# A change to a kernel

A Trainium2 kernel in raw Bass. Each change is traced through the code before it is run; then its result is given, and at the end why.

## The inputs

From the reference program:

~~~python
kernel_name = 'mk_perceiver_d1_seqx_r4_8a0a61'
~~~

The reference program's inputs, by name, type and shape:

~~~text
x: float32 [8, 64, 256]
ctx_1024: float32 [8, 1024, 256]
L0_xattn_Wq: float32 [256, 256]
L0_xattn_Wkv: float32 [32, 256]
L0_xattn_Wc: float32 [256, 256]
L0_attn_wq: float32 [1024, 256]
L0_attn_wk: float32 [1024, 256]
L0_attn_wv: float32 [1024, 256]
L0_attn_wo: float32 [256, 1024]
L0_ffn_rW1: float32 [128, 256]
L0_ffn_rb1: float32 [128]
L0_ffn_ln_g: float32 [128]
L0_ffn_ln_b: float32 [128]
L0_ffn_rW2: float32 [8, 128]
L0_ffn_rb2: float32 [8]
L0_ffn_qW: float32 [8, 256, 256]
L0_ffn_qb: float32 [8, 256]
L0_ffn_kW: float32 [8, 256, 256]
L0_ffn_kb: float32 [8, 256]
L0_ffn_vW: float32 [8, 256, 256]
L0_ffn_vb: float32 [8, 256]
L0_ffn_oW: float32 [8, 256, 256]
L0_ffn_ob: float32 [8, 256]
~~~

## The kernel

This version passes the check below. Parts that the changes do not touch are left out, as marked.

~~~python
from contextlib import ExitStack
import concourse.bass as bass
from concourse import mybir
F32 = mybir.dt.float32
U32 = mybir.dt.uint32
ALU = mybir.AluOpType
ACT = mybir.ActivationFunctionType
AX = mybir.AxisListType
P = 128
EPS = 1e-5
NORM_GROUPS = [(0, 1, 2, 3), (0, 1), (2, 3), (0, 1), (2, 3), (0, 1, 2, 3)]
class Tile:
    def __init__(self, c, i=None, first=0):
        self.c, self.i = c, i
        self.n = first + c if i is None else 8 * i + (first + c)
        self.two = c % 2
        self.t = c % 4
        self.weights = (c // 4) % 2
        self.expert = c // 4 if i is None else 2 * i + c // 4
    def count(self, per_tile, extra=0):
        return self.n * per_tile + extra
def wait(eng, sem, value):
    if isinstance(value, int) and value <= 0:
        return
    eng.wait_ge(sem, value)
# ... lines 26 to 28 left out
def build(nc, A):
    x_d, out_d = A["x"], A["out"]
    NT, D, H = 4, 256, 16
    B, L, M = A["ctxT"].shape[0], 64, A["ctxT"].shape[3]
    NE = A["w_qkv"].shape[0]
    C = D // P
    HP = H // 2
    CORE0 = NT
    LAST = NT * NE
    ctx = ExitStack()
    with ctx:
        def sb(name, shape, dt=F32):
# ... lines 41 to 49 stand in the diff
        pair_mask = const[:, 136:138]
        causal = const[:, 138:202]
        iota = const[:, 202:210]
        minus_half = const[:, 210:214]
        row_base = sb("row_base", [P, NT], U32)
        xres = sb("xres", [P, NT, D])
        xn = sb("xn", [P, NT, D])
        xnT = sb("xnT", [P, C, NT * P])
# ... lines 58 to 62 left out
        q2T = big[:, 0:8 * 512].rearrange("p (h n) -> p h n", h=HP)
        k2blk = big[:, 4096:12288].rearrange("p (h b j k) -> p h b j k", h=HP, b=B, j=2)
        v2 = big[:, 12288:16384].rearrange("p (b h d) -> p b h d", b=B, h=HP)
        w1q = sb("w1q", [P, C, D])
        w1kv = sb("w1kv", [P, C, 32])
        w1kr = sb("w1kr", [P, C, 8, 16])
# ... lines 69 to 72 left out
        rows = sb("rows", [P, NT], U32)
        mem = sb("mem", [P, NT, D])
        memT = sb("memT", [P, 2, C, P])
        w2q = sb("w2q", [P, C, 1024])
        w2k = sb("w2k", [P, C, 1024])
        w2v = sb("w2v", [P, C, 1024])
        w2o = sb("w2o", [P, HP, D])
        O2T = sb("O2T", [P, 2, HP, P])
# ... lines 81 to 86 left out
        hid = sb("hid", [P, NT, P])
# ... lines 88 to 103 left out
        qkT = sb("qkT", [P, 2, 2 * C, P])
# ... lines 105 to 111 left out
        recip = sb("recip", [P, 2, H])
# ... lines 113 to 117 left out
        ld_mem = [sem(f"ld_mem{t}") for t in range(NT)]
# ... lines 119 to 124 left out
        ln_done = sem("ln_done")
        xT_made, xT_copied = sem("xT_made"), sem("xT_copied")
        x_added = sem("x_added")
        q1_made, q1_copied = sem("q1_made"), sem("q1_copied")
        match_made, match_max, match_read = sem("match_made"), sem("match_max"), sem("match_read")
        rows_ready = sem("rows_ready")
        memT_made, memT_copied = sem("memT_made"), sem("memT_copied")
        kv1_made, k1_copied, v1_copied = sem("kv1_made"), sem("k1_copied"), sem("v1_copied")
# ... lines 133 to 137 left out
        sub_done = sem("sub_done")
        exp_done = sem("exp_done")
        sum_done = sem("sum_done")
        recip_done, r_ready = sem("recip_done"), sem("r_ready")
        p_ready = sem("p_ready")
# ... lines 143 to 149 stand in the diff
        o2_made, o2_act, o2_dve = sem("o2_made"), sem("o2_act"), sem("o2_dve")
        y2_made = sem("y2_made")
        h_made, hT_made, hT_copied, l_made = sem("h_made"), sem("hT_made"), sem("hT_copied"), sem("l_made")
        r_chain, r_exp_in, r_exp = sem("r_chain"), sem("r_exp_in"), sem("r_exp")
        h_ready, hid_normed = sem("h_ready"), sem("hid_normed")
        gates_ready, gT_made, gT_copied = sem("gates_ready"), sem("gT_made"), sem("gT_copied")
        y_all = sem("y_all")
        final_ready = sem("final_ready")
        def k_of(T, shared):
# ... lines 159 to 164 stand in the diff
            sp.dma_start(xres[:, :, :], x_d.rearrange("(t p) d -> p t d", p=P)).then_inc(ld["x"], 16)
            sp.dma_start(const[:, :], A["const"]).then_inc(ld["const"], 16)
# ... lines 167 to 172 stand in the diff
                    sp.dma_start(w1c[:, :, :], A["w1c"]).then_inc(ld["w1"], 16)
            for t, (name, dst) in enumerate((("w2q", w2q), ("w2k", w2k), ("w2v", w2v), ("w2o", w2o))):
                sp.wait_ge(ld_mem[t], 16)
                sp.dma_start(dst[:, :, :], A[name]).then_inc(ld[name], 16)
            sp.dma_start(rw1[:, :, :], A["rw1"]).then_inc(ld["router"], 16)
            sp.dma_start(rw2[:, :], A["rw2"]).then_inc(ld["router"], 16)
            for dst, name in ((rb1, "rb1"), (lng, "ln_g"), (lnb, "ln_b"), (rb2, "rb2")):
                sp.dma_start(dst[:, :], A[name].partition_broadcast(P)).then_inc(ld["router"], 16)
            sp.dma_start(ob[:, :], A["ob"]).then_inc(ld["ob"], 16)
            def load_expert(e, par, before):
                wait(sp, qk_made, 4 * before)
                wait(sp, v_made, 4 * before)
                sp.dma_start(wqkv[:, par, :], row_of(A["w_qkv"], e)).then_inc(ld_wqkv[par], 16)
                wait(sp, v_copied, 4 * before)
                sp.dma_start(vb[:, par, :], row_of(A["vb"], e).unsqueeze(0).partition_broadcast(P)).then_inc(ld_vb[par], 16)
# ... lines 188 to 202 left out
        def _(pe):
            mm = nc.tensor.matmul
# ... lines 205 to 215 left out
            def core_transposes(T):
                pe.wait_ge(p_ready, T.count(1, 1))
                for half in range(2):
                    wait(pe, pT_copied, T.count(2, half - 1))
                    for j in range(4):
                        p = 4 * half + j
                        last = nc.tensor.transpose(
                            bank[2 + half][:, j * P:(j + 1) * P],
                            E[:, T.two, 2 * p:2 * p + 2].rearrange("p h k -> p (h k)"), ident)
                    last.then_inc(pT_made, 1)
            def core_heads(T, v_sem, v_count):
                pe.wait_ge(pT_copied, T.count(2, 2))
                pe.wait_ge(v_sem, v_count)
                wait(pe, o_copied, T.count(1))
                for p in range(HP):
                    c, q = p // 4, 32 * (p % 4)
                    for b in range(2):
                        last = mm(bank[4][q:q + 32, c * P + 64 * b:c * P + 64 * b + 64], vblk[:, T.two, b, p, :],
# ... lines 234 to 248 stand in the diff
                    last = mm(bank[4 + m][:, :], w1q[:, c, m * P:(m + 1) * P], xnT[:, c, :],
                              start=(c == 0), stop=(c == C - 1))
                last.then_inc(q1_made, 1)
# ... lines 252 to 291 stand in the diff
                for c in range(C):
# ... lines 293 to 349 stand in the diff
                        for b in range(2):
                            last = mm(bank[half][64 * b:64 * b + 64, j * P:(j + 1) * P],
                                      q2T[:, 4 * half + j, t * P + 64 * b:t * P + 64 * b + 64],
                                      k2blk[:, 4 * half + j, 2 * t + b].rearrange("p j k -> p (j k)"),
                                      start=True, stop=True)
                    last.then_inc(s2_made, 1)
            def transposes2(t):
                pe.wait_ge(s2_p, t + 1)
                for half in range(2):
                    wait(pe, pT2_copied, 2 * t + half - 1)
                    for j in range(4):
                        p = 4 * half + j
                        last = nc.tensor.transpose(bank[2 + half][:, j * P:(j + 1) * P],
                                                   E[:, t % 2, 2 * p:2 * p + 2].rearrange("p h k -> p (h k)"), ident)
# ... lines 364 to 376 stand in the diff
                last.then_inc(o2_made, 1)
            def y2(t):
                pe.wait_ge(o2_act, 2 * t + 2)
                pe.wait_ge(o2_dve, 2 * t + 2)
                if t == 0:
                    pe.wait_ge(ld["w2o"], 16)
                for p in range(HP):
# ... lines 384 to 404 stand in the diff
                    last = mm(bank[4][:, t * P:(t + 1) * P], xnT[:, c, t * P:(t + 1) * P], rw1[:, c, :],
                              start=(c == 0), stop=(c == C - 1))
            last.then_inc(h_made, 1)
            def qk(T):
                if T.t == 0:
                    pe.wait_ge(ld_wqkv[T.weights], 16 * (T.c // 8 + 1) if T.i is None else 16 * T.i + 16 * (T.c // 8 + 1))
                wait(pe, qk_copied, T.n - CORE0)
# ... lines 412 to 417 left out
            def v(T):
                wait(pe, o_copied, T.n - 1)
# ... lines 420 to 441 left out
            def step(k, i=None, bounds=(0, LAST)):
# ... lines 443 to 455 left out
                if there(k - 2):
                    made = Tile(k, i, CORE0).n - CORE0
# ... lines 458 to 485 left out
        def _(act):
            def copy(dst, src):
                return nc.scalar.activation(dst, src, ACT.Copy)
            def act_kblk(T, k_sem, k_count, shared):
                act.wait_ge(k_sem, k_count)
                wait(act, s_made, T.count(2, -2))
                for h in range(8 - ACT_HEADS, 8):
                    last = nc.scalar.activation(kblk[:, T.two, :, :, h, :], k_of(T, shared), ACT.Copy,
                                                scale=head_mask[:, h:h + 1])
                last.then_inc(kblk_act, 1)
            def core_exp(T):
                for c in range(2):
                    act.wait_ge(sub_done, T.count(2, c + 1))
                    part = E[:, T.two, 8 * c:8 * c + 8].rearrange("p h k -> p (h k)")
                    nc.scalar.activation(part, part, ACT.Exp).then_inc(exp_done, 1)
            def core_copy_pT(T):
                wait(act, o_made, T.count(1, -1))
                for half in range(2):
                    act.wait_ge(pT_made, T.count(2, half + 1))
                    copy(PT[:, T.two, 4 * half:4 * half + 4].rearrange("p h q -> p (h q)"),
                         bank[2 + half][:, :]).then_inc(pT_copied, 1)
            def core_copy_o(T):
# ... lines 508 to 556 stand in the diff
                    part = E[:, t % 2, 8 * half:8 * half + 8].rearrange("p h k -> p (h k)")
                    nc.scalar.activation(part, part, ACT.Exp).then_inc(s2_exp, 1)
            def copy_pT2(t):
                wait(act, o2_made, 2 * (t - 1))
                for half in range(2):
# ... lines 562 to 581 stand in the diff
                wait(act, kblk_dve, T.count(1, -1))
                for j in range(2 * C):
                    last = nc.scalar.activation(qkT[:, T.two, j, :], bank[5][:, j * P:(j + 1) * P], ACT.Identity,
                                                bias=wqkv[:, T.weights, 3 * C * D + j:3 * C * D + j + 1])
                last.then_inc(qk_copied, 1)
            def step(k, i=None):
                def there(s):
                    return i is not None or 0 <= s < LAST
# ... lines 590 to 614 left out
        def _(pool):
            nc.gpsimd.memset(vblk[:, :, :, :, :], 0.0).then_inc(vblk_zero, 1)
            def root(group):
                ts = NORM_GROUPS[group]
                sl = slice(ts[0], ts[-1] + 1)
                pool.wait_ge(ln_mom, sum(len(g) for g in NORM_GROUPS[:group + 1]))
                nc.gpsimd.tensor_scalar(rstd[:, sl], moments[:, sl, 1], EPS, None, ALU.add).then_inc(ln_eps, 1)
                pool.wait_ge(ln_eps, group + 1)
                nc.gpsimd.tensor_tensor(rstd[:, sl], rstd[:, sl], minus_half[:, 0:len(ts)], ALU.pow)\
                  .then_inc(ln_rstd, 1)
            def scale(two, r, r_sem, r_count, done):
                pool.wait_ge(r_sem, r_count)
                nc.gpsimd.tensor_tensor(E[:, two], E[:, two], r[:, two, :].unsqueeze(2).to_broadcast([P, H, L]),
                                        ALU.mult).then_inc(done, 1)
            pool.wait_ge(ld["const"], 32)
            root(0)
# ... lines 631 to 646 stand in the diff
            root(3)
            root(4)
            def step(k, i=None):
                def there(s):
                    return i is not None or 0 <= s < LAST
# ... lines 652 to 663 left out
        @block.vector
        def _(dve):
# ... lines 666 to 680 stand in the diff
                dve.wait_ge(k_sem, k_count)
                wait(dve, s_made, T.count(2, -2))
                for h in range(8 - ACT_HEADS):
                    last = ve.tensor_scalar(kblk[:, T.two, :, :, h, :], k_of(T, shared), head_mask[:, h:h + 1], None,
                                            ALU.mult)
                last.then_inc(kblk_dve, 1)
            def core_softmax(T):
                for c in range(2):
                    dve.wait_ge(s_made, T.count(2, c + 1))
                    ve.tensor_reduce(mx[:, T.two, 8 * c:8 * c + 8], bank[c][:, :].rearrange("p (h k) -> p h k", h=8),
                                     AX.X, ALU.max).then_inc(max_done, 1)
                wait(dve, pT_made, T.count(2, -2))
                for c in range(2):
                    dve.wait_ge(max_done, T.count(2, c + 1))
                    ve.tensor_tensor(E[:, T.two, 8 * c:8 * c + 8], bank[c][:, :].rearrange("p (h k) -> p h k", h=8),
                                     bc(mx[:, T.two, 8 * c:8 * c + 8], L), ALU.subtract).then_inc(sub_done, 1)
            def core_sum(T, gated):
                wait(dve, p_ready, T.count(1, -1))
                for c in range(2):
                    dve.wait_ge(exp_done, T.count(2, c + 1))
                    ve.tensor_reduce(ssum[:, T.two, 8 * c:8 * c + 8], E[:, T.two, 8 * c:8 * c + 8], AX.X, ALU.add)\
                      .then_inc(sum_done, 1)
                dve.wait_ge(sum_done, T.count(2, 2))
                ve.reciprocal(recip[:, T.two], ssum[:, T.two]).then_inc(recip_done, 1)
                if gated:
                    dve.wait_ge(recip_done, T.count(1, 1))
                    e = T.expert
# ... lines 708 to 717 stand in the diff
                dve.wait_ge(match_read, t + 1)
                ve.tensor_tensor(rows[:, t:t + 1], top8i[:, t, 0:1], row_base[:, t:t + 1], ALU.add)\
                  .then_inc(rows_ready, 1)
            def copy_v1(t):
                dve.wait_ge(k1_copied, t + 1)
                wait(dve, o_made, t - 1)
                for h2 in range(2):
                    r = slice(64 * h2, 64 * h2 + 64)
# ... lines 726 to 780 stand in the diff
                    ve.tensor_reduce(mx[:, t % 2, hs], E[:, t % 2, hs], AX.X, ALU.max).then_inc(s2_max, 1)
                for half in range(2):
# ... lines 783 to 786 left out
            def sum2(t):
                wait(dve, s2_p, t - 1)
                for half in range(2):
                    hs = slice(8 * half, 8 * half + 8)
                    dve.wait_ge(s2_exp, 2 * t + half + 1)
# ... lines 792 to 817 stand in the diff
                ins.then_inc(r_chain, 1)
                dve.wait_ge(r_chain, links[0])
            dve.wait_ge(h_made, 1)
# ... lines 821 to 827 stand in the diff
              .then_inc(h_ready, 1)
            dve.wait_ge(l_made, 1)
            l_ps = bank[1][:, 0:NT * NE].rearrange("p (t e) -> p t e", t=NT)
            link(ve.tensor_tensor(logit[:, :, :], l_ps, rb2[:, :].unsqueeze(1).to_broadcast([P, NT, NE]), ALU.add))
# ... lines 832 to 886 left out
def kernel(**inputs):
# ... lines 888 to 894 left out
    x, ctx = g["x"], g["ctx_1024"]
# ... lines 896 to 922 left out
        packs.append(np.concatenate(parts, axis=1))
# ... lines 924 to 933 left out
    ], axis=1).astype(np.float32)
# ... lines 935 to 945 left out
~~~

## The check

Each version is built for the chip and then run in the instruction-level simulator with its race detector on. The run must end, and the outputs must be finite and agree with the reference within bounds. A version can fail by a data race, a semaphore race, a deadlock, NaN or inf, wrong values, a read of memory that it has not written, or a refusal by the build. The simulator fills memory that was never written with NaN and refuses most reads of bytes that still belong to an earlier tile.

## Change 1, to the kernel above

~~~diff
--- before.py
+++ after.py
@@ -41,9 +41,11 @@
             return ctx.enter_context(nc.sbuf_tensor(name, shape, dt))
         def sem(name):
             return ctx.enter_context(nc.semaphore(name))
-        bank = [ctx.enter_context(nc.psum_tensor(f"bank{i}", [P, 512], F32)) for i in range(6)]
-        match_banks = ctx.enter_context(nc.psum_tensor("bank67", [P, 1024], F32))
-        bank += [match_banks[:, 0:512], match_banks[:, 512:1024]]
+        pair_of_banks = [ctx.enter_context(nc.psum_tensor(f"banks{2 * i}{2 * i + 1}", [P, 1024], F32)) for i in range(4)]
+        bank = [pair_of_banks[i // 2][:, 512 * (i % 2):512 * (i % 2) + 512] for i in range(8)]
+        MATCH_PAIR = (3, 0, 1, 3)
+        KV_BANK = (5, 4, 5, 5)
+        PROJECTED = 12
         const = sb("const", [P, A["const"].shape[1]])
         ident = const[:, 0:128]
         head_mask = const[:, 128:136]
@@ -143,7 +145,8 @@
         pT_made, pT_copied = sem("pT_made"), sem("pT_copied")
         o_made, o_copied = sem("o_made"), sem("o_copied")
         y_made = sem("y_made")
-        p2_made, p2_act, p2_dve = sem("p2_made"), sem("p2_act"), sem("p2_dve")
+        p2_even, p2_odd = sem("p2_even"), sem("p2_odd")
+        p2_act, p2_dve = sem("p2_act"), sem("p2_dve")
         s2_made, s2_masked, s2_max, s2_sub, s2_exp, s2_sum, s2_recip, s2_p = (
             sem(f"s2_{n}") for n in ("made", "masked", "max", "sub", "exp", "sum", "recip", "p"))
         pT2_made, pT2_copied = sem("pT2_made"), sem("pT2_copied")
@@ -159,6 +162,15 @@
             if shared:
                 return qkT[:, T.two, C, :].rearrange("p (b k) -> p b k", b=2).unsqueeze(1).to_broadcast([P, C, 2, L])
             return qkT[:, T.two, C:2 * C].rearrange("p c (b k) -> p c b k", b=2)
+        def copied(n, source, copy, masked):
+            pair, j = n // PROJECTED, n % PROJECTED
+            if j >= HP:
+                return copy(v2[:, 4 * pair + j - HP].rearrange("p h d -> p (h d)"), source[:, :])
+            copy(q2T[:, j, D * pair:D * pair + D], source[:, 0:D])
+            for h2 in range(2):
+                last = masked(k2blk[:, j, 4 * pair:4 * pair + 4, h2, :], source[:, D:2 * D].rearrange("p (b k) -> p b k", b=4),
+                              pair_mask[:, h2:h2 + 1])
+            return last
         block = ctx.enter_context(nc.Block())
         @block.sync
         def _(sp):
@@ -167,6 +179,8 @@
             sp.dma_start(row_base[:, :], A["row_base"]).then_inc(ld["const"], 16)
             sp.dma_start(w1q[:, :, :], A["w1q"]).then_inc(ld["w1"], 16)
             for b in range(B):
+                if b == 6:
+                    sp.wait_ge(rows_ready, 1)
                 sp.dma_start(ctxT[:, b], A["ctxT"][b]).then_inc(ld_ctx[b], 16)
                 if b == 0:
                     sp.dma_start(w1kv[:, :, :], A["w1kv"]).then_inc(ld["w1"], 16)
@@ -234,15 +248,17 @@
                                   PT[:, T.two, p, 64 * b:64 * b + 64], start=True, stop=True,
                                   tile_position=(0, q))
                 last.then_inc(o_made, 1)
-            def transpose_xn(first):
-                for t in range(NT):
-                    pe.wait_ge(ln_done, first + t + 1)
+            def transpose_xn(norm, pair, into):
+                for t in (2 * pair, 2 * pair + 1):
+                    pe.wait_ge(ln_done, NT * norm + t + 1)
                     for c in range(C):
-                        last = nc.tensor.transpose(bank[t][:, c * P:(c + 1) * P], xn[:, t, c * P:(c + 1) * P], ident)
-                    last.then_inc(xT_made, 1)
+                        j = C * (t % 2) + c
+                        last = nc.tensor.transpose(into[:, j * P:(j + 1) * P], xn[:, t, c * P:(c + 1) * P], ident)
+                last.then_inc(xT_made, 1)
             pe.wait_ge(ld["const"], 32)
-            transpose_xn(0)
-            pe.wait_ge(xT_copied, NT)
+            for pair in range(2):
+                transpose_xn(0, pair, bank[pair])
+            pe.wait_ge(xT_copied, 2)
             pe.wait_ge(ld["w1"], 48)
             for m in range(C):
                 for c in range(C):
@@ -252,40 +268,48 @@
             pe.wait_ge(q1_copied, C)
             pe.wait_ge(w1kr_ready, 1)
             def match(t):
-                wait(pe, match_read, t)
+                if t == NT - 1:
+                    pe.wait_ge(match_read, 1)
                 for b in range(2):
                     pe.wait_ge(ld_ctx[2 * t + b], 16)
                 for half in range(M // 512):
                     for b in range(2):
                         for c in range(C):
-                            last = mm(bank[6 + half][64 * b:64 * b + 64, :],
+                            last = mm(bank[2 * MATCH_PAIR[t] + half][64 * b:64 * b + 64, :],
                                       q1T[:, c, t * P + 64 * b:t * P + 64 * b + 64],
                                       ctxT[:, 2 * t + b, c, half * 512:(half + 1) * 512],
                                       start=(c == 0), stop=(c == C - 1))
                 last.then_inc(match_made, 1)
             def mem_transposes(t):
                 pe.wait_ge(ld_mem[t], 16)
-                wait(pe, k1_copied, t)
-                wait(pe, v1_copied, t)
+                if t >= 2:
+                    wait(pe, k1_copied, (0, 0, 1, 3)[t])
+                    wait(pe, v1_copied, (0, 0, 1, 3)[t])
                 for c in range(C):
-                    last = nc.tensor.transpose(bank[5][:, c * P:(c + 1) * P], mem[:, t, c * P:(c + 1) * P], ident)
+                    last = nc.tensor.transpose(bank[KV_BANK[t]][:, c * P:(c + 1) * P], mem[:, t, c * P:(c + 1) * P], ident)
                 last.then_inc(memT_made, 1)
             def kv1(t):
                 pe.wait_ge(memT_copied, t + 1)
                 for c in range(C):
-                    mm(bank[5][:, 256:384], w1kr[:, c].rearrange("p h d -> p (h d)"),
+                    mm(bank[KV_BANK[t]][:, 256:384], w1kr[:, c].rearrange("p h d -> p (h d)"),
                        memT[:, t % 2, c, :], start=(c == 0), stop=(c == C - 1))
                 for b in range(2):
                     for h2 in range(2):
                         for c in range(C):
-                            last = mm(bank[5][64 * h2:64 * h2 + 64, 384 + 16 * b:400 + 16 * b],
+                            last = mm(bank[KV_BANK[t]][64 * h2:64 * h2 + 64, 384 + 16 * b:400 + 16 * b],
                                       memT[:, t % 2, c, 64 * b:64 * b + 64], w1kv[:, c, 16:32],
                                       start=(c == 0), stop=(c == C - 1))
                 last.then_inc(kv1_made, 1)
             def scores1(t):
+                if t == 0:
+                    pe.wait_ge(match_read, 2)
                 core_scores(Tile(t), lambda c, b: q1T[:, c, t * P + 64 * b:t * P + 64 * b + 64], None, 0)
+            def transposes1(t):
+                if t == 0:
+                    pe.wait_ge(match_read, 3)
+                core_transposes(Tile(t))
             def heads1(t):
-                core_heads(Tile(t), v1_copied, t + 1)
+                core_heads(Tile(t), v1_copied, max(t + 1, 2))
             def y1(t):
                 pe.wait_ge(o_copied, t + 1)
                 pe.wait_ge(match_read, NT)
@@ -293,57 +317,43 @@
                     last = mm(bank[6 + t // 2][:, D * (t % 2):D * (t % 2) + D], OT[:, t, c, :], w1c[:, c, :],
                               start=(c == 0), stop=(c == C - 1))
                 last.then_inc(y_made, 1)
-            match(0)
-            match(1)
-            mem_transposes(0)
-            kv1(0)
-            match(2)
-            scores1(0)
-            mem_transposes(1)
-            kv1(1)
-            match(3)
-            core_transposes(Tile(0))
-            scores1(1)
-            mem_transposes(2)
-            kv1(2)
-            heads1(0)
-            core_transposes(Tile(1))
-            scores1(2)
-            mem_transposes(3)
-            kv1(3)
-            heads1(1)
-            y1(0)
-            core_transposes(Tile(2))
-            scores1(3)
-            heads1(2)
-            y1(1)
-            core_transposes(Tile(3))
-            y1(2)
-            heads1(3)
-            y1(3)
-            transpose_xn(NT)
-            pe.wait_ge(xT_copied, 2 * NT)
-            outputs = [(w, h) for h in range(HP) for w in (w2q, w2k)] + [(w2v, b) for b in range(B)]
-            for j, (w, k) in enumerate(outputs):
-                if j == 0:
+            def transpose_xn2(pair):
+                if pair == 0:
+                    pe.wait_ge(k1_copied, NT)
+                    pe.wait_ge(v1_copied, NT)
+                else:
+                    pe.wait_ge(p2_act, PROJECTED // 2)
+                transpose_xn(1, pair, bank[5])
+            def project(n):
+                pair, j = n // PROJECTED, n % PROJECTED
+                if n < 2:
                     for name in ("w2q", "w2k", "w2v"):
                         pe.wait_ge(ld[name], 16)
-                if j >= 6:
-                    pe.wait_ge(p2_act if j % 2 == 0 else p2_dve, (j - 6) // 2 + 1)
-                if w is w2v:
+                pe.wait_ge(xT_copied, 2 + pair + 1)
+                if n % 2 == 0:
+                    into, made = bank[5], p2_even
+                    wait(pe, p2_act, n // 2)
+                else:
+                    into, made = bank[6 + pair], p2_odd
+                    wait(pe, p2_dve, n // 2)
+                if j < HP:
+                    for i, w in enumerate((w2q, w2k)):
+                        for c in range(C):
+                            last = mm(into[:, D * i:D * i + D], w[:, c, j * P:(j + 1) * P],
+                                      xnT[:, c, 2 * P * pair:2 * P * pair + 2 * P], start=(c == 0), stop=(c == C - 1))
+                else:
+                    b = 4 * pair + j - HP
                     wide = w2v[:, :, :].rearrange("p c (h j d) -> p c h j d", h=HP, j=2)
                     for h2 in range(2):
                         for c in range(C):
-                            last = mm(bank[j % 6][64 * h2:64 * h2 + 64, :], xnT[:, c, 64 * k:64 * k + 64],
+                            last = mm(into[64 * h2:64 * h2 + 64, :], xnT[:, c, 64 * b:64 * b + 64],
                                       wide[:, c, :, h2, :], start=(c == 0), stop=(c == C - 1))
-                else:
-                    for c in range(C):
-                        last = mm(bank[j % 6][:, :], w[:, c, k * P:(k + 1) * P], xnT[:, c, :],
-                                  start=(c == 0), stop=(c == C - 1))
-                last.then_inc(p2_made, 1)
-            pe.wait_ge(p2_act, 12)
-            pe.wait_ge(p2_dve, 12)
+                last.then_inc(made, 1)
             def scores2(t):
+                pe.wait_ge(p2_act, PROJECTED // 2 * (t // 2 + 1))
+                pe.wait_ge(p2_dve, PROJECTED // 2 * (t // 2 + 1))
+                if t == 0:
+                    pe.wait_ge(sub_done, 2 * NT)
                 for half in range(2):
                     wait(pe, s2_masked, 2 * t + half - 1)
                     for j in range(4):
@@ -364,13 +374,15 @@
                     last.then_inc(pT2_made, 1)
             def heads2(t, half):
                 pe.wait_ge(pT2_copied, 2 * t + half + 1)
+                if t + half == 0:
+                    pe.wait_ge(o_copied, NT)
                 wait(pe, o2_act, 2 * t + half)
                 wait(pe, o2_dve, 2 * t + half)
                 for j in range(4):
                     for b in range(2):
                         for h2 in range(2):
                             r = slice(64 * h2, 64 * h2 + 64)
-                            last = mm(bank[4 + h2][r, j * P + 64 * b:j * P + 64 * b + 64],
+                            last = mm(bank[4][r, j * P + 64 * b:j * P + 64 * b + 64],
                                       v2[r, 2 * t + b, 4 * half + j, :],
                                       PT[r, t % 2, 4 * half + j, 64 * b:64 * b + 64], start=True, stop=True,
                                       tile_position=(64 * h2, 64 * h2))
@@ -384,21 +396,79 @@
                     last = mm(bank[6 + t // 2][:, D * (t % 2):D * (t % 2) + D], O2T[:, t % 2, p, :], w2o[:, p, :],
                               start=(p == 0), stop=(p == HP - 1))
                 last.then_inc(y2_made, 1)
+            match(0)
+            match(1)
+            match(2)
+            mem_transposes(0)
+            kv1(0)
+            match(3)
+            mem_transposes(1)
+            scores1(0)
+            kv1(1)
+            mem_transposes(2)
+            kv1(2)
+            scores1(1)
+            transposes1(0)
+            heads1(0)
+            scores1(2)
+            y1(0)
+            transposes1(1)
+            mem_transposes(3)
+            heads1(1)
+            kv1(3)
+            y1(1)
+            transposes1(2)
+            heads1(2)
+            scores1(3)
+            y1(2)
+            transpose_xn2(0)
+            project(1)
+            project(0)
+            project(3)
+            project(2)
+            project(5)
+            transposes1(3)
+            project(4)
+            heads1(3)
+            project(7)
+            y1(3)
+            for n in (6, 9, 8, 11, 10):
+                project(n)
             scores2(0)
+            transpose_xn2(1)
+            project(13)
+            project(12)
             scores2(1)
+            for n in (15, 14, 17, 16):
+                project(n)
             transposes2(0)
+            project(19)
             heads2(0, 0)
+            project(18)
             heads2(0, 1)
-            for t in range(1, NT):
-                if t + 1 < NT:
-                    scores2(t + 1)
-                transposes2(t)
-                y2(t - 1)
-                heads2(t, 0)
-                heads2(t, 1)
-            y2(NT - 1)
-            transpose_xn(2 * NT)
-            pe.wait_ge(xT_copied, 3 * NT)
+            project(21)
+            project(20)
+            project(23)
+            project(22)
+            transposes2(1)
+            scores2(2)
+            y2(0)
+            heads2(1, 0)
+            scores2(3)
+            heads2(1, 1)
+            transposes2(2)
+            y2(1)
+            heads2(2, 0)
+            heads2(2, 1)
+            transposes2(3)
+            heads2(3, 0)
+            y2(2)
+            heads2(3, 1)
+            transpose_xn(2, 0, bank[5])
+            y2(3)
+            pe.wait_ge(xT_copied, 5)
+            transpose_xn(2, 1, bank[5])
+            pe.wait_ge(xT_copied, 6)
             pe.wait_ge(ld["router"], 96)
             for t in range(NT):
                 for c in range(C):
@@ -508,49 +578,29 @@
                 wait(act, y_made, T.count(1, -3))
                 act.wait_ge(o_made, T.count(1, 1))
                 copy(OT[:, T.t].rearrange("p c q -> p (c q)"), bank[4][:, 0:C * P]).then_inc(o_copied, 1)
-            def copy_xT(first):
-                for t in range(NT):
-                    act.wait_ge(xT_made, first + t + 1)
-                    copy(xnT[:, :, t * P:(t + 1) * P],
-                         bank[t][:, 0:C * P].rearrange("p (c q) -> p c q", c=C)).then_inc(xT_copied, 1)
-            copy_xT(0)
+            def copy_xT(norm, pair, source):
+                act.wait_ge(xT_made, 2 * norm + pair + 1)
+                copy(xnT[:, :, 2 * P * pair:2 * P * pair + 2 * P].rearrange("p c (t q) -> p c t q", t=2),
+                     source[:, :].rearrange("p (t c q) -> p c t q", t=2, c=C)).then_inc(xT_copied, 1)
+            for pair in range(2):
+                copy_xT(0, pair, bank[pair])
             for m in range(C):
                 act.wait_ge(q1_made, m + 1)
                 copy(q1T[:, m, :], bank[4 + m][:, :]).then_inc(q1_copied, 1)
             def copy_memT(t):
                 act.wait_ge(memT_made, t + 1)
-                copy(memT[:, t % 2].rearrange("p c q -> p (c q)"), bank[5][:, 0:C * P]).then_inc(memT_copied, 1)
+                copy(memT[:, t % 2].rearrange("p c q -> p (c q)"), bank[KV_BANK[t]][:, 0:C * P]).then_inc(memT_copied, 1)
             def copy_k1(t):
                 act.wait_ge(kv1_made, t + 1)
                 wait(act, kblk_dve, t - 1)
-                copy(qkT[:, t % 2, C, :], bank[5][:, 256:384]).then_inc(k1_copied, 1)
+                copy(qkT[:, t % 2, C, :], bank[KV_BANK[t]][:, 256:384]).then_inc(k1_copied, 1)
+            def kblk1(t):
                 act_kblk(Tile(t), k1_copied, t + 1, True)
-            copy_memT(0)
-            copy_k1(0)
-            copy_memT(1)
-            copy_k1(1)
-            core_exp(Tile(0))
-            core_copy_pT(Tile(0))
-            copy_memT(2)
-            copy_k1(2)
-            core_exp(Tile(1))
-            core_copy_o(Tile(0))
-            core_copy_pT(Tile(1))
-            copy_memT(3)
-            copy_k1(3)
-            core_exp(Tile(2))
-            core_copy_o(Tile(1))
-            core_copy_pT(Tile(2))
-            core_exp(Tile(3))
-            core_copy_o(Tile(2))
-            core_copy_pT(Tile(3))
-            core_copy_o(Tile(3))
-            copy_xT(NT)
-            for n in range(12):
-                j = 2 * n
-                act.wait_ge(p2_made, j + 1)
-                dst = q2T[:, n, :] if n < HP else v2[:, j - 16].rearrange("p h d -> p (h d)")
-                copy(dst, bank[j % 6][:, :]).then_inc(p2_act, 1)
+            def copy_projected(n):
+                act.wait_ge(p2_even, n // 2 + 1)
+                copied(n, bank[5], copy, masked).then_inc(p2_act, 1)
+            def masked(dst, src, mask):
+                return nc.scalar.activation(dst, src, ACT.Copy, scale=mask)
             def exp2(t):
                 for half in range(2):
                     act.wait_ge(s2_sub, 2 * t + half + 1)
@@ -562,20 +612,65 @@
                     act.wait_ge(pT2_made, 2 * t + half + 1)
                     copy(PT[:, t % 2, 4 * half:4 * half + 4].rearrange("p h q -> p (h q)"),
                          bank[2 + half][:, :]).then_inc(pT2_copied, 1)
-            def copy_o2(t):
+            def copy_o2(t, half):
                 wait(act, y2_made, t - 1)
-                for half in range(2):
-                    act.wait_ge(o2_made, 2 * t + half + 1)
-                    copy(O2T[0:64, t % 2, 4 * half:4 * half + 4].rearrange("p h q -> p (h q)"),
-                         bank[4][0:64, :]).then_inc(o2_act, 1)
+                act.wait_ge(o2_made, 2 * t + half + 1)
+                copy(O2T[0:64, t % 2, 4 * half:4 * half + 4].rearrange("p h q -> p (h q)"),
+                     bank[4][0:64, :]).then_inc(o2_act, 1)
+            copy_memT(0)
+            copy_k1(0)
+            kblk1(0)
+            copy_memT(1)
+            copy_k1(1)
+            kblk1(1)
+            copy_memT(2)
+            copy_k1(2)
+            core_exp(Tile(0))
+            kblk1(2)
+            core_exp(Tile(1))
+            core_copy_pT(Tile(0))
+            core_copy_o(Tile(0))
+            core_exp(Tile(2))
+            core_copy_pT(Tile(1))
+            copy_memT(3)
+            core_copy_o(Tile(1))
+            copy_k1(3)
+            kblk1(3)
+            core_copy_pT(Tile(2))
+            core_copy_o(Tile(2))
+            copy_xT(1, 0, bank[5])
+            core_exp(Tile(3))
+            copy_projected(0)
+            copy_projected(2)
+            core_copy_pT(Tile(3))
+            core_copy_o(Tile(3))
+            for n in (4, 6, 8, 10):
+                copy_projected(n)
+            copy_xT(1, 1, bank[5])
+            copy_projected(12)
             exp2(0)
+            copy_projected(14)
+            copy_projected(16)
             exp2(1)
-            for t in range(NT):
-                copy_pT2(t)
-                copy_o2(t)
-                if t + 2 < NT:
-                    exp2(t + 2)
-            copy_xT(2 * NT)
+            copy_pT2(0)
+            copy_projected(18)
+            copy_o2(0, 0)
+            copy_projected(20)
+            copy_o2(0, 1)
+            copy_projected(22)
+            copy_pT2(1)
+            exp2(2)
+            copy_o2(1, 0)
+            exp2(3)
+            copy_o2(1, 1)
+            copy_pT2(2)
+            copy_o2(2, 0)
+            copy_o2(2, 1)
+            copy_pT2(3)
+            copy_o2(3, 0)
+            copy_o2(3, 1)
+            copy_xT(2, 0, bank[5])
+            copy_xT(2, 1, bank[5])
             def copy_qk(T):
                 act.wait_ge(qk_made, T.n - CORE0 + 1)
                 wait(act, s_made, T.count(2, -2))
@@ -631,16 +726,17 @@
             pool.wait_ge(ld["w1"], 48)
             nc.gpsimd.tensor_copy(w1kr[:, :, :, :], w1kv[:, :, 0:16].unsqueeze(2).to_broadcast([P, C, 8, 16]))\
               .then_inc(w1kr_ready, 1)
-            order = [("g", 0), ("g", 1), ("g", 2), ("s", 0), ("g", 3), ("s", 1), ("s", 2), ("s", 3)]
-            for what, t in order:
-                if what == "g":
-                    pool.wait_ge(rows_ready, t + 1)
-                    pool.indirect_dma_start(
-                        mem[:, t, :], None, A["ctx"],
-                        bass.IndirectOffsetOnAxis(ap=rows[:, t:t + 1], axis=0)).then_inc(ld_mem[t], 16)
-                else:
-                    scale(t % 2, recip, recip_done, t + 1, p_ready)
+            def gather(t):
+                pool.wait_ge(rows_ready, t + 1)
+                pool.indirect_dma_start(
+                    mem[:, t, :], None, A["ctx"],
+                    bass.IndirectOffsetOnAxis(ap=rows[:, t:t + 1], axis=0)).then_inc(ld_mem[t], 16)
+            for t in range(NT):
+                gather(t)
+            for t in range(NT - 1):
+                scale(t % 2, recip, recip_done, t + 1, p_ready)
             root(1)
+            scale((NT - 1) % 2, recip, recip_done, NT, p_ready)
             root(2)
             for t in range(NT):
                 scale(t % 2, recip, s2_recip, t + 1, s2_p)
@@ -666,15 +762,16 @@
             ve = nc.vector
             def bc(ap, n):
                 return ap.unsqueeze(2).to_broadcast([P, ap.shape[1], n])
-            def normalise(group, ts, src, dst, done):
-                before = sum(len(g) for g in NORM_GROUPS[:group])
-                for j, t in enumerate(ts):
+            def norm_moments(group, src):
+                ts, before = NORM_GROUPS[group], sum(len(g) for g in NORM_GROUPS[:group])
+                for t in ts:
                     ve.bn_stats(stats[:, t], src(t)).then_inc(ln_stat, 1)
                 for j, t in enumerate(ts):
                     dve.wait_ge(ln_stat, before + j + 1)
                     ve.bn_aggr(moments[:, t], stats[:, t]).then_inc(ln_mom, 1)
+            def norm_apply(group, src, dst, done):
                 dve.wait_ge(ln_rstd, group + 1)
-                for t in ts:
+                for t in NORM_GROUPS[group]:
                     ve.tensor_scalar(dst(t), src(t), moments[:, t, 0:1], rstd[:, t:t + 1],
                                      ALU.subtract, ALU.mult).then_inc(done, 1)
             def core_kblk(T, k_sem, k_count, shared):
@@ -708,10 +805,11 @@
                     gate = gates[:, T.t, e:e + 1] if isinstance(e, int) else gates[:, T.t, bass.ds(e, 1)]
                     ve.tensor_scalar(rgate[:, T.two], recip[:, T.two], gate, None, ALU.mult).then_inc(r_ready, 1)
             dve.wait_ge(ld["x"], 16)
-            normalise(0, NORM_GROUPS[0], lambda t: xres[:, t], lambda t: xn[:, t], ln_done)
+            norm_moments(0, lambda t: xres[:, t])
+            norm_apply(0, lambda t: xres[:, t], lambda t: xn[:, t], ln_done)
             def search(t):
                 dve.wait_ge(match_made, t + 1)
-                whole = match_banks[:, :]
+                whole = pair_of_banks[MATCH_PAIR[t]][:, :]
                 ve.max(top8[:, t], whole).then_inc(match_max, 1)
                 dve.wait_ge(match_max, t + 1)
                 ve.max_index(top8i[:, t], top8[:, t], whole).then_inc(match_read, 1)
@@ -726,55 +824,34 @@
                     for b in range(2):
                         last = ve.tensor_copy(
                             vblk[r, t % 2, b, :, 16 * h2:16 * h2 + 16],
-                            bank[5][r, 384 + 16 * b:400 + 16 * b].unsqueeze(1).to_broadcast([64, HP, 16]))
+                            bank[KV_BANK[t]][r, 384 + 16 * b:400 + 16 * b].unsqueeze(1).to_broadcast([64, HP, 16]))
                 last.then_inc(v1_copied, 1)
-            def add_y(t, done, count):
-                dve.wait_ge(done, count)
-                ve.tensor_tensor(xres[:, t], bank[6 + t // 2][:, D * (t % 2):D * (t % 2) + D], xres[:, t], ALU.add)\
-                  .then_inc(x_added, 1)
+            def add_y(stage, pair, made):
+                dve.wait_ge(made, 2 * pair + 2)
+                for t in (2 * pair, 2 * pair + 1):
+                    ve.tensor_tensor(xres[:, t], bank[6 + pair][:, D * (t % 2):D * (t % 2) + D], xres[:, t], ALU.add)\
+                      .then_inc(x_added, 1)
+                dve.wait_ge(x_added, NT * stage + 2 * pair + 2)
+                norm_moments(1 + 2 * stage + pair, lambda t: xres[:, t])
+            def norm_y(stage, pair):
+                norm_apply(1 + 2 * stage + pair, lambda t: xres[:, t], lambda t: xn[:, t], ln_done)
             dve.wait_ge(ld["const"], 32)
             dve.wait_ge(vblk_zero, 1)
-            def kv(t):
+            def kblk1(t):
                 core_kblk(Tile(t), k1_copied, t + 1, True)
-                copy_v1(t)
-            search(0)
-            search(1)
-            kv(0)
-            search(2)
-            core_softmax(Tile(0))
-            core_sum(Tile(0), False)
-            kv(1)
-            search(3)
-            core_softmax(Tile(1))
-            core_sum(Tile(1), False)
-            kv(2)
-            core_softmax(Tile(2))
-            core_sum(Tile(2), False)
-            kv(3)
-            core_softmax(Tile(3))
-            core_sum(Tile(3), False)
-            for half in range(2):
-                for t in (2 * half, 2 * half + 1):
-                    add_y(t, y_made, 2 * half + 2)
-                dve.wait_ge(x_added, 2 * half + 2)
-                normalise(1 + half, NORM_GROUPS[1 + half], lambda t: xres[:, t], lambda t: xn[:, t], ln_done)
-            for n in range(12):
-                j = 2 * n + 1
-                dve.wait_ge(p2_made, j + 1)
-                if n < HP:
-                    src = bank[j % 6][:, :].rearrange("p (b k) -> p b k", b=B)
-                    for h2 in range(2):
-                        last = ve.tensor_scalar(k2blk[:, n, :, h2, :], src, pair_mask[:, h2:h2 + 1], None, ALU.mult)
-                else:
-                    last = ve.tensor_copy(v2[:, j - 16].rearrange("p h d -> p (h d)"), bank[j % 6][:, :])
-                last.then_inc(p2_dve, 1)
-            def softmax2(t):
+            def copy_projected(n):
+                dve.wait_ge(p2_odd, n // 2 + 1)
+                copied(n, bank[6 + n // PROJECTED], ve.tensor_copy, masked).then_inc(p2_dve, 1)
+            def masked(dst, src, mask):
+                return ve.tensor_scalar(dst, src, mask, None, ALU.mult)
+            def mask2(t):
                 wait(dve, pT2_made, 2 * (t - 1))
                 for half in range(2):
                     hs = slice(8 * half, 8 * half + 8)
                     dve.wait_ge(s2_made, 2 * t + half + 1)
                     ve.tensor_tensor(E[:, t % 2, hs], bank[half][:, :].rearrange("p (h k) -> p h k", h=8),
                                      causal.unsqueeze(1).to_broadcast([P, 8, L]), ALU.add).then_inc(s2_masked, 1)
+            def softmax2(t):
                 for half in range(2):
                     hs = slice(8 * half, 8 * half + 8)
                     dve.wait_ge(s2_masked, 2 * t + half + 1)
@@ -792,26 +869,71 @@
                     ve.tensor_reduce(ssum[:, t % 2, hs], E[:, t % 2, hs], AX.X, ALU.add).then_inc(s2_sum, 1)
                 dve.wait_ge(s2_sum, 2 * t + 2)
                 ve.reciprocal(recip[:, t % 2], ssum[:, t % 2]).then_inc(s2_recip, 1)
-            def copy_o2(t):
+            def copy_o2(t, half):
                 wait(dve, y2_made, t - 1)
-                for half in range(2):
-                    dve.wait_ge(o2_made, 2 * t + half + 1)
-                    ve.tensor_copy(O2T[64:128, t % 2, 4 * half:4 * half + 4].rearrange("p h q -> p (h q)"),
-                                   bank[5][64:128, :]).then_inc(o2_dve, 1)
+                dve.wait_ge(o2_made, 2 * t + half + 1)
+                ve.tensor_copy(O2T[64:128, t % 2, 4 * half:4 * half + 4].rearrange("p h q -> p (h q)"),
+                               bank[4][64:128, :]).then_inc(o2_dve, 1)
+            search(0)
+            search(1)
+            search(2)
+            kblk1(0)
+            copy_v1(0)
+            search(3)
+            core_softmax(Tile(0))
+            kblk1(1)
+            kblk1(2)
+            core_sum(Tile(0), False)
+            core_softmax(Tile(1))
+            copy_v1(1)
+            core_sum(Tile(1), False)
+            core_softmax(Tile(2))
+            copy_v1(2)
+            core_sum(Tile(2), False)
+            copy_v1(3)
+            add_y(0, 0, y_made)
+            kblk1(3)
+            norm_y(0, 0)
+            core_softmax(Tile(3))
+            copy_projected(1)
+            core_sum(Tile(3), False)
+            copy_projected(3)
+            copy_projected(5)
+            copy_projected(7)
+            add_y(0, 1, y_made)
+            norm_y(0, 1)
+            copy_projected(9)
+            copy_projected(11)
+            mask2(0)
             softmax2(0)
+            copy_projected(13)
+            mask2(1)
             sum2(0)
             softmax2(1)
+            copy_projected(15)
             sum2(1)
-            for t in range(NT):
-                copy_o2(t)
-                if t + 2 < NT:
-                    softmax2(t + 2)
-                    sum2(t + 2)
-            for half in range(2):
-                for t in (2 * half, 2 * half + 1):
-                    add_y(t, y2_made, 2 * half + 2)
-                dve.wait_ge(x_added, NT + 2 * half + 2)
-                normalise(3 + half, NORM_GROUPS[3 + half], lambda t: xres[:, t], lambda t: xn[:, t], ln_done)
+            copy_projected(17)
+            copy_o2(0, 0)
+            copy_projected(19)
+            copy_projected(21)
+            copy_projected(23)
+            copy_o2(0, 1)
+            mask2(2)
+            softmax2(2)
+            mask2(3)
+            copy_o2(1, 0)
+            sum2(2)
+            softmax2(3)
+            copy_o2(1, 1)
+            sum2(3)
+            add_y(1, 0, y2_made)
+            copy_o2(2, 0)
+            copy_o2(2, 1)
+            norm_y(1, 0)
+            copy_o2(3, 0)
+            copy_o2(3, 1)
+            add_y(1, 1, y2_made)
+            norm_y(1, 1)
             links = [0]
             def link(ins):
                 links[0] += 1
@@ -821,7 +943,8 @@
             dve.wait_ge(ld["router"], 96)
             h_ps = bank[4][:, :].rearrange("p (t j) -> p t j", t=NT)
             link(ve.tensor_tensor(hid[:, :, :], h_ps, rb1[:, :].unsqueeze(1).to_broadcast([P, NT, P]), ALU.add))
-            normalise(5, NORM_GROUPS[5], lambda t: hid[:, t], lambda t: hid[:, t], hid_normed)
+            norm_moments(5, lambda t: hid[:, t])
+            norm_apply(5, lambda t: hid[:, t], lambda t: hid[:, t], hid_normed)
             dve.wait_ge(hid_normed, NT)
             link(ve.tensor_tensor(hid[:, :, :], hid[:, :, :], lng[:, :].unsqueeze(1).to_broadcast([P, NT, P]), ALU.mult))
             ve.tensor_tensor(hid[:, :, :], hid[:, :, :], lnb[:, :].unsqueeze(1).to_broadcast([P, NT, P]), ALU.add)\
~~~

### Trace

1. Hunks in order.
- PSUM becomes four [P,1024] pair tensors, with `bank[i]` as AP halves. `MATCH_PAIR`, `KV_BANK` and `PROJECTED` are new.
- `p2_made` splits into `p2_even` and `p2_odd`.
- `copied` evacuates a combined q/k or v projection.
- SP waits for `rows_ready` 1 before ctxT 6.
- `transpose_xn` works per pair, four 128-column blocks in one bank.
- match, kv1 and mem_transposes change banks. `transposes1` is new, and heads1 waits for `v1_copied` ≥ max(t+1, 2).
- `transpose_xn2` and `project` use bank 5 and banks 6/7. The waits of scores2 change, and heads2 uses bank 4 only.
- The PE, ACT and DVE orders are rewritten.
- `copy_xT` works per pair. `kblk1`, `copy_projected` and per-half `copy_o2` are new.
- Pool runs gathers 0..3, scales 0..2, root(1), scale 3, root(2).
- DVE splits normalise and softmax2.

2. PSUM space: 4 × 4 KiB = 16 KiB per partition, all eight banks as before. Each `bank[i]` starts at column 0 or 512 of a pair, so a 512-column matmul stays in one bank.

3. Can SP's wait on `rows_ready` 1 lock up? Search 0 needs match(0), which needs ctx 0 and 1 plus `ld["w1"]` 48. w1q, w1kv and w1c are all issued by b = 0, so nothing behind the wait is needed. match(3) alone needs ctx 6 and 7.

4. Match banks. match(0) takes 6/7, match(1) 0/1, match(2) 2/3, match(3) 6/7 after `match_read` 1. Banks 0/1 held xn transposes, closed by `pe.wait_ge(xT_copied, 2)`. scores1(0) writes 0/1 after `match_read` 2, and transposes1(0) writes 2/3 after `match_read` 3. y1 waits for `match_read` NT.

5. KV banks are 5, 4, 5, 5. mem_transposes(2) waits for k1 and v1 at 1; mem_transposes(3) waits for both at 3. heads1(0) overwrites bank 4 after `v1_copied` 2, and copy_v1(1) itself waits for `k1_copied` 2, so ACT's read of bank 4 is covered too. Slot reuse of memT: copy_memT(2) follows copy_k1(0), which waited for `kv1_made` 1. For qkT, copy_k1(3) waits for `kblk_dve` 2.

6. `transpose_xn` and `copy_xT`, run by hand. The write uses `j = C * (t % 2) + c` and `into[:, j * P:(j + 1) * P]`. For pair 0: block 0 = (t0,c0), block 1 = (t0,c1), block 2 = (t1,c0), block 3 = (t1,c1). The bank layout is therefore (t c q), 512 columns.

7. Does the copy put those blocks in the right place? The destination is `xnT[:, :, 2 * P * pair:2 * P * pair + 2 * P].rearrange("p c (t q) -> p c t q", t=2)`, with indices [p, c, t, q]. The source is `rearrange("p (t c q) -> p t c q", t=2, c=C)`, with indices [p, t, c, q]. The engine pairs elements by position. At [.,0,1,.] the destination is c = 0, t = 1, and the source is t = 0, c = 1, block 1. At [.,1,0,.] the destination is c = 1, t = 0, and the source is block 2. Both shapes are [128,2,2,128] because C = 2 and t = 2, so no shape check can object.

8. Could a reader compensate? The q1 matmuls read `xnT[:, c, :]` against `w1q[:, c, ...]`, so c must be the feature half and the column must be the token. `project` reads `xnT[:, c, 2 * P * pair:...]` with `w[:, c, ...]`, and v reads columns `64 * b`. The router reads `xnT[:, c, t * P:(t + 1) * P]` with `rw1[:, c, :]`. Each expects (c, t). Thus half 1 of tile 0 sits where half 0 of tile 1 belongs, and vice versa, for every pair and all three norms. The removed version copied one t at a time with `"p (c q) -> p c q"`, which was consistent. The values become finite and wrong: tile 0 is projected with its first half and tile 1's first half. Every written block is defined, so no NaN comes from this, and the match index stays within the 1024 columns.

9. Remaining order. PE's transpose_xn2(0) waits for `ln_done` 5 and 6 from norm_y(0,0). That needs root(1), which Pool reaches after scale(2), itself fed by core_sum(2) earlier on DVE. scores1(3) comes before it on PE and needs DVE's kblk1(3), placed before norm_y. No cycle.

10. Projection counts. project(3) needs `p2_dve` 1 and DVE's copy_projected(1) precedes core_sum(3). project(2) needs `p2_act` 1, with ACT's copy_projected(0) after core_exp(3). transposes1(3) needs `p_ready` 4, from scale 3 behind root(1); core_sum(3) needs `exp_done` 8, already reachable. add_y(0,1) needs `y_made` 4; copy_projected(7) before it is served by project(7), ahead of y1(3). Even and odd n each rise in order through 22 and 23, so the counts match.

11. Is bank 7 free at project(13)? `xT_copied` 4 implies `ln_done` 8, after DVE's adds from bank 7. scores2(0) waits for `sub_done` 8 for banks 0/1, and y2(2) reuses bank 7 after `p2_dve` 12 in scores2(2).

12. heads2 puts both row tiles (64*h2, 64*h2) into bank 4, at partitions 0-63 and 64-127, and ACT and DVE read those halves together. The Trainium skill's PSUM page measures collisions per bank and 32-partition quadrant, with different quadrants of one bank clean for different engines; for row tiles the measured error is also for one quadrant, though it quotes the vendor's stricter sentence on row tiles in a bank. The quadrants here are disjoint. This leaves some doubt of a reported conflict, not a certainty.

13. `copied` operands: q2T takes source 0:256, k2blk takes [P,4,64] with a [P,1] mask, a form already used with head_mask on ACT. Legal.

14. Weighing: the swapped c/t pairing in `copy_xT` is certain on every schedule and corrupts q1, the second projections and the router input. The shared bank in heads2 is only a possible conflict and is met later. The forecast is a run that ends with finite outputs that disagree with the reference.

Verdict before the run: it gives wrong values (chance of passing: 3 in 100).

### Result

The version passed the check.

## Why change 1 passed

A near version deadlocked:

~~~text
DeadlockException: Deadlock detected!
simulate(): machine quiescent with 53 timeline(s) still parked — deadlock:
  core 0 I-100: parked on SemWait { wait: SyncWait { sync_type: semaphore, id: 149, ant_name: Some("qk_made"), wait_mode: sem_ge_reg, wait_value: None, wait_reg: Some("SP_tmp_97") }, receive_overhead_ns: 0 }
  core 0 I-2068: parked on SemWait { wait: SyncWait { sync_type: semaphore, id: 144, ant_name: Some("memT_made"), wait_mode: sem_ge_imm, wait_value: Some(3), wait_reg: None }, receive_overhead_ns: 8 }
[cut]
~~~

From that version to this one:

~~~diff
--- before.py
+++ after.py
@@ -284,6 +284,6 @@
                 pe.wait_ge(ld_mem[t], 16)
                 if t >= 2:
-                    wait(pe, k1_copied, t)
-                    wait(pe, v1_copied, t)
+                    wait(pe, k1_copied, (0, 0, 1, 3)[t])
+                    wait(pe, v1_copied, (0, 0, 1, 3)[t])
                 for c in range(C):
                     last = nc.tensor.transpose(bank[KV_BANK[t]][:, c * P:(c + 1) * P], mem[:, t, c * P:(c + 1) * P], ident)
@@ -327,5 +327,5 @@
             def project(n):
                 pair, j = n // PROJECTED, n % PROJECTED
-                if n == 1:
+                if n < 2:
                     for name in ("w2q", "w2k", "w2v"):
                         pe.wait_ge(ld[name], 16)
~~~

The easiest place to break was the reuse of bank 5 by `mem_transposes(2)`. `KV_BANK = (5, 4, 5, 5)` puts tile 1 in bank 4, so tile 2 overwrites only tile 0's data. `(0, 0, 1, 3)[t]` asks for exactly that: `k1_copied` and `v1_copied` at 1.

The near version waited for `t`, so `v1_copied` at 2. That increment comes from `copy_v1(1)`, which the Vector engine issues after `core_softmax(Tile(1))`. That softmax needs `s_made` from `scores1(1)`, which PE issues after `mem_transposes(2)`. The cycle closes. The Vector engine in fact parks even earlier, at `kblk1(2)`, which waits for `k1_copied` 3 and so for `kv1(2)`, also issued behind `mem_transposes(2)`. The other changed line, `if n < 2`, only adds waits to `project(0)` and cannot lift a deadlock. The message fits: a wait on `memT_made` for 3 is `copy_memT(2)` on ACT, starved by the blocked PE. The wait on `qk_made` is the load of a later expert, likely only a consequence.

At value 1, `copy_v1(0)` stands before `core_softmax(Tile(0))`, so the wait is met. For t = 3 the value stays 3: tile 2 used bank 5, and `copy_v1(2)`, with the work queued before it, needs nothing from PE later than `scores1(2)` (`kv1(2)`, `transposes1(0)` and `heads1(0)` come earlier), and `scores1(2)` is issued before `mem_transposes(3)`. Bank 4 is protected separately: `heads1(0)` waits for `max(t + 1, 2)`. The rule comes from the code: in-order queues and these counts.

The trace in hindsight. Step 7 failed, and steps 8 and 14 rest on it. It gave the source of `copy_xT` as `"p (t c q) -> p t c q"`, but the pattern that fits the passing values is `"p (t c q) -> p c t q"`, matching the destination's `"p c (t q) -> p c t q"`. At c = 0, t = 1 both sides then name block 2, (t1, c0). Rereading the right-hand side of the pattern would have shown it; the equal sizes of t and c would indeed have hidden a swap.

Step 5 read the right waits but checked only that the bank was free. It never asked whether the awaited copies stand behind work that needs the waiting PE, and step 9's cycle search began after this point.

Step 12's doubt does exist in the passing version: both row tiles write `bank[4]`, in disjoint quadrants. The Trainium skill's PSUM page quotes the vendor against different row tiles in one bank at a time, while its measured error is for one quadrant. On a chip this is not run.

To carry over. When tiles rotate through banks by a table and the engine orders are rewritten, take each reuse wait's count from the bank's last user, then check that the awaited copy does not depend on work queued behind the wait. Quote both sides of a rearranged copy exactly before calling its axes swapped.
